# A change to a kernel

A Trainium2 kernel in raw Bass. Each change is traced through the code before it is run; then its result is given, and at the end why.

## The inputs

From the reference program:

~~~python
kernel_name = 'mk_gnn_preln_d2_gnn_r32_90ce99'
~~~

The reference program's inputs, by name, type and shape:

~~~text
x: float32 [3125, 128]
src: int32 [53125]
dst: int32 [53125]
edge_attr_64: float32 [53125, 64]
edge_weight: float32 [53125]
L0_gnn_W_lin: float32 [128, 128]
L0_gnn_b_lin: float32 [128]
L0_gnn_W_edge: float32 [64, 128]
L0_gnn_b_edge: float32 [128]
L1_gnn_W1: float32 [128, 128]
L1_gnn_b1: float32 [128]
L1_gnn_W2: float32 [128, 128]
L1_gnn_b2: float32 [128]
~~~

## The kernel

This version passes the check below. Parts that the changes do not touch are left out, as marked.

~~~python
from contextlib import ExitStack
import concourse.bass as bass
from concourse import mybir
F32 = mybir.dt.float32
BF16 = mybir.dt.bfloat16
I32 = mybir.dt.int32
ALU = mybir.AluOpType
ACT = mybir.ActivationFunctionType
P = 128
BANK = 512
def build_graph_layers(nc, x, src, dst, edge_attr, edge_weight, W_lin, b_lin, W_edge, b_edge,
                       W1, b1, W2, b2, out):
    N, D = x.shape
    E, DE = edge_attr.shape
    T = -(-N // P)
    NP = T * P
    NR = N - (T - 1) * P
    C = -(-E // P)
    ER = E - (C - 1) * P
    K = 4
    PL = C // K
    LROW = K * P
    LR = E - (PL - 1) * LROW
    DX = DE + 2
    NB = -(-NP // BANK)
    EPS = 1e-5
    assert C % K == 0 and PL <= P and D == P and DX <= P
    TC = T + 1
# ... lines 29 to 37 left out
    wmat = nc.dram_tensor("wmat", [NP, NP], F32, kind="Internal").ap()
    with ExitStack() as ctx:
        def sb(name, shape, dt=F32):
            return ctx.enter_context(nc.sbuf_tensor(name, shape, dt))
        def sem(name):
            return ctx.enter_context(nc.semaphore(name))
        def psum(name, shape, dt=F32):
            return ctx.enter_context(nc.psum_tensor(name, shape, dt))
        x_sb = sb("x_sb", [P, T, D])
        z_sb = sb("z_sb", [P, T, D])
        sumT = sb("sumT", [P, NP])
        edge_buf = sb("edge_buf", [P, 2 * T * DX])
        edgeT = edge_buf[:, 0:NP]
# ... lines 51 to 53 left out
        wslot = arena[:, :].rearrange("p (k n) -> p k n", k=4)
# ... lines 55 to 63 left out
        edge_acc = sb("edge_acc", [P, T, DX])
# ... lines 65 to 68 left out
        hslot = sb("hslot", [P, 4, D])
# ... lines 70 to 84 left out
        parts = [scratch[:, q * (NP // 2):(q + 1) * (NP // 2)].bitcast(BF16) for q in range(2)]
# ... lines 86 to 89 left out
        before = sb("before", [P, C])
# ... lines 91 to 99 left out
        erow = sb("erow", [P, 2, DX])
        gath = sb("gath", [P, 2, D])
        msg = sb("msg", [P, 2, D])
        wl = sb("wl", [P, D])
        we = sb("we", [P, D])
        be = sb("be", [P, D])
        w1 = sb("w1", [P, D])
        w2 = sb("w2", [P, D])
        b1s = sb("b1s", [P, D])
        b2s = sb("b2s", [P, D])
        stats = sb("stats", [P, T, 6])
        mv = sb("mv", [P, T, 2])
        std = sb("std", [P, T])
        rstd = sb("rstd", [P, T])
# ... lines 114 to 119 stand in the diff
        x_in = sem("x_in")
        lists_in = sem("lists_in")
        weights_in = sem("weights_in")
        pads_set = sem("pads_set")
# ... lines 124 to 126 left out
        bias_sum = sem("bias_sum")
# ... lines 128 to 145 left out
        ln_std = sem("ln_std")
        z_ready = sem("z_ready")
# ... lines 148 to 164 left out
        edge_added = sem("edge_added")
        row_ready = sem("row_ready")
        parts_ready = sem("parts_ready")
        h_ready = sem("h_ready")
        row_summed = sem("row_summed")
        last_added = sem("last_added")
        last_taken = sem("last_taken")
        w_out = [sem(f"w_out{k}") for k in range(2)]
        w_stored = sem("w_stored")
        edge_t = sem("edge_t")
        w_in = [sem(f"w_in{k}") for k in range(4)]
        w_used = sem("w_used")
        sum_done = sem("sum_done")
# ... lines 178 to 188 stand in the diff
        FIRST = 1
        ZL = T - 1 - FIRST * NSTG
        WEIGHED = range(2, TC, 3)
        BY_ACT = TC - len(WEIGHED)
        STORES = 4
        PIECES = [3, 5, 7, 9, 11, 13, 15, 17, 19, 21, 23, 24]
        PIECE = 6 * BANK // len(PIECES)
        def upper_half(ap):
# ... lines 197 to 202 stand in the diff
        def build_tiles(eng, body):
            for par in range(2):
                body(0, par)
            with eng.Fori(1, T // 2) as tt:
                for par in range(2):
                    body(tt, par)
            body(T // 2, 0)
        @block.sync
        def _(sp):
# ... lines 212 to 221 left out
            sp.dma_start(x_sb[:, 0:T - 1, :], x[0:(T - 1) * P, :].rearrange("(t p) f -> p t f", p=P)).then_inc(x_in, 16)
            sp.wait_ge(pads_set, 6)
            sp.dma_start(x_sb[0:NR, T - 1, :], x[(T - 1) * P:N, :]).then_inc(x_in, 16)
# ... lines 225 to 229 left out
            sp.dma_start(wl[:, :], W_lin).then_inc(weights_in, 16)
            sp.dma_start(w1[:, :], W1).then_inc(weights_in, 16)
            sp.dma_start(w2[:, :], W2).then_inc(weights_in, 16)
            sp.dma_start(we[0:DE, :], W_edge).then_inc(weights_in, 16)
            sp.dma_start(we[DE:DE + 1, :], b_lin.rearrange("(a d) -> a d", a=1)).then_inc(weights_in, 16)
            sp.dma_start(be[DE:DE + 1, :], b_edge.rearrange("(a d) -> a d", a=1)).then_inc(weights_in, 16)
            sp.dma_start(b1s[:, :], b1.rearrange("(a d) -> a d", a=1).broadcast_to([P, D])).then_inc(weights_in, 16)
            sp.dma_start(b2s[:, :], b2.rearrange("(a d) -> a d", a=1).broadcast_to([P, D])).then_inc(weights_in, 16)
            fast = sorted_fits(sp)
            with sp.If(fast):
                def stage_load(unit, k, last=False):
                    row = unit * (UNIT * P) + k * (STG * P)
                    if last:
# ... lines 243 to 245 left out
                        sp.dma_start(stage[0:ER, k, STG - 1, 0:DE], edge_attr[(C - 1) * P:E, :]).then_inc(stage_in[k], 16)
                    else:
                        sp.dma_start(stage[:, k, :, 0:DE],
                                     edge_attr[bass.ds(row, STG * P), :].rearrange("(c p) f -> p c f", p=P)).then_inc(stage_in[k], 16)
                    sp.dma_start(stage[:, k, :, DE:REC],
                                 metaX[:, bass.ds(unit * UNIT + k * STG, STG), :]).then_inc(stage_in[k], 16)
# ... lines 252 to 270 left out
                def load_records(t, par):
                    sp.wait_ge(diag_taken, t + 1)
                    at = records[bass.ds(t * (P * TC), P * TC), :].rearrange("(p j) r -> p j r", p=P)
# ... lines 274 to 276 left out
                with sp.Fori(0, (T - 3) // 2) as tt:
# ... lines 278 to 281 left out
                for k in range(NSTG):
                    sp.wait_ge(scattered[k], (UNITS - 1) * 16 * STG)
                    stage_load(UNITS - 1, k, last=(k == NSTG - 1))
                load_records(T - 3, (T - 3) % 2)
                for k in range(NSTG):
                    sp.wait_ge(scattered[k], UNITS * 16 * STG)
                for t in (T - 2, T - 1):
                    load_records(t, t % 2)
# ... lines 290 to 303 stand in the diff
                sp.wait_ge(gen_consts, 2)
                with sp.Fori(0, HALF - 1) as i:
                    for k in range(2):
                        sp.wait_ge(chunk_done, 2 * i + k + 1)
                        sp.dma_start(erow[:, k, 0:DE], edge_attr[bass.ds(i * (2 * P) + k * P, P), :]).then_inc(erow_in[k], 16)
                sp.wait_ge(chunk_done, C - 1)
                sp.dma_start(erow[:, 0, 0:DE], edge_attr[(C - 2) * P:(C - 1) * P, :]).then_inc(erow_in[0], 16)
                sp.wait_ge(chunk_done, C)
                sp.dma_start(erow[0:ER, 1, 0:DE], edge_attr[(C - 1) * P:E, :]).then_inc(erow_in[1], 16)
# ... lines 313 to 325 stand in the diff
            pool.memset(listI[:, 1, :], N - 1).then_inc(pads_set, 1)
            pool.memset(listF[:, 2, :], 0.0).then_inc(pads_set, 1)
            pool.iota(iotaF[:, :], [[1, P]], base=0, channel_multiplier=0,
                      allow_small_or_imprecise_dtypes=True).then_inc(pool_consts, 1)
# ... lines 330 to 332 left out
            pool.memset(x_sb[:, T - 1, :], 0.0).then_inc(pads_set, 1)
            pool.memset(we[:, :], 0.0).then_inc(pads_set, 1)
# ... lines 335 to 337 left out
            pool.memset(edge_acc[:, :, :], 0.0).then_inc(pool_consts, 1)
            fast = sorted_fits(pool)
            with pool.If(fast):
# ... lines 341 to 345 left out
                def scatter_units(first, end):
                    with pool.Fori(first, end) as n:
                        for k in range(NSTG):
                            pool.wait_ge(stage_in[k], n * 32 + 32)
                            pool.sem_inc(pool_turn, 1)
# ... lines 351 to 362 left out
            with pool.Else():
                pool.iota(iota_n, [[1, NP]], base=0, channel_multiplier=0,
                          allow_small_or_imprecise_dtypes=True).then_inc(gen_consts, 1)
                pool.memset(erow[:, :, :], 1.0).then_inc(gen_consts, 1)
                for r in range(3):
                    pool.wait_ge(table_out, 16 * (r + 1))
                    with pool.Fori(0, HALF) as i:
                        for k in range(2):
                            pool.wait_ge(idx_ready, 2 * i + k + 1 + r * C)
                            pool.wait_ge(msg_ready, 2 * i + k + 1 + r * C)
                            pool.sem_inc(pool_turn, 1)
                            pool.indirect_dma_start(
                                out=gath[:, k, :], out_offset=None, in_=table[:, :],
                                in_offset=bass.IndirectOffsetOnAxis(ap=slotI[:, k, :], axis=0)).then_inc(gath_in[k], 16)
        @block.scalar
# ... lines 378 to 386 stand in the diff
                def weigh(tt, u):
                    s, j = u % 4, u % TC
                    if j in WEIGHED:
                        return
                    act.wait_ge(ohd_ready, tt * (2 * TC) + u + 1)
                    act.activation(ohw[:, s, :], ohs[:, s, :], ACT.Copy,
                                   scale=rec[:, (u // TC) % 2, j, DE + 1:DE + 2]).then_inc(ohw_ready, 1)
                AHEAD = 2
                def take_last(t):
                    act.wait_ge(last_added, t)
                    act.activation(last_row[:, :], work[0][:, 3 * P:4 * P], ACT.Copy).then_inc(last_taken, 1)
                def store_row(tt, par, q):
                    if q == 0:
                        act.wait_ge(row_ready, tt * 2 + (par + 1))
                    cols = slice(q * NP // STORES, (q + 1) * NP // STORES)
                    act.dma_start(wmat[bass.ds(tt * (2 * P) + par * P, P), cols], rows[:, par, 1, cols]).then_inc(w_out[par], 16)
                def tile(tt, par):
                    t = tt * 2 + par
                    first = isinstance(tt, int) and tt == 0 and par == 0
                    before_ = (tt, 0) if par else (tt - 1, 1)
                    for j in range(TC):
# ... lines 408 to 410 left out
                        if j == 0:
                            act.wait_ge(row_summed, t + 1)
                            act.wait_ge(edge_added, t + 1)
                        if j % 4 == 2 and j // 4 < STORES and not first:
                            store_row(*before_, j // 4)
                        if j == TC - 1:
                            if not first:
                                act.wait_ge(w_out[1 - par], before_[0] * (16 * STORES) + 16 * STORES)
                            continue
                        act.wait_ge(built, tt * (2 * TC) + (u + 5))
                        if j == 4 and not first:
                            take_last(tt * 2 + par)
                        act.activation(rows[:, par, :, j * P:(j + 1) * P],
                                       work[j % 2][:, 0:2 * P].rearrange("p (m n) -> p m n", m=2), ACT.Copy)
                        act.activation(edge_row[:, par, j, :], work[j % 2][:, 2 * P:2 * P + DX], ACT.Copy).then_inc(evac, 1)
                for u in range(AHEAD):
                    weigh(0, u)
                build_tiles(act, tile)
                for q in range(STORES):
# ... lines 430 to 468 stand in the diff
            pe.wait_ge(pool_consts, 6)
            pe.wait_ge(lists_f, 2)
            for f in range(3):
                for k in range(K):
                    mm = pe.transpose(acc[:, f * BANK + k * PL:f * BANK + (k + 1) * PL],
                                      listF[0:PL, f, k * P:(k + 1) * P], ident[0:PL, 0:PL])
            mm.then_inc(lists_t, 1)
            pe.wait_ge(oh_src_ready, 1)
            tot = acc[0:T, 7 * BANK:7 * BANK + C]
            for j in range(T):
                mm = pe.matmul(tot, pick[:, T - 1 - j:2 * T - 1 - j], oh_src[:, j, :], start=(j == 0), stop=(j == T - 1))
            mm.then_inc(tot_done, 1)
            G = 5
            pairs = acc[0:G * T, 5 * BANK:5 * BANK + G * T].rearrange("p (c j) -> p c j", c=G)
            src_by_chunk = oh_src.rearrange("p j c -> p c j")
            def count_pairs(lo, hi):
                for q in range(lo, hi):
# ... lines 486 to 498 left out
            mm = pe.matmul(pairs[0:T, 0, :], oh_dst[:, (C - 1) * T:C * T], src_by_chunk[:, C - 1, :],
                           start=False, stop=True, skip_group_check=True)
            mm.then_inc(pairs_done, 1)
            pe.wait_ge(pairs_copied, 1)
            for g in range(G):
                mm = pe.matmul(acc[0:T, 4 * BANK:4 * BANK + T], ident[0:G * T, g * T:(g + 1) * T],
                               cnt[0:G * T, g * T:(g + 1) * T], start=(g == 0), stop=(g == G - 1))
            mm.then_inc(count_done, 1)
# ... lines 507 to 510 left out
            pe.matmul(acc[0:1, 6 * BANK + 64:6 * BANK + 65], bad[:, 2:3], ones_col[:, :], start=True, stop=True).then_inc(bad_done, 1)
            def clear_sums(n, bs):
                for lo, hi in bs:
                    pe.matmul(acc[0:n, lo:hi], zeros[:, 0:n], zeros[:, 0:hi - lo], start=True, stop=False,
                              skip_group_check=True)
            def chunk_sums(r):
                n = DX if r == 0 else P
                clear_sums(n, banks)
                with pe.Fori(0, HALF) as i:
                    for k in range(2):
                        if r == 0:
                            pe.wait_ge(erow_in[k], i * 16 + 16)
                            pe.wait_ge(ew_ready, 2 * i + k + 1)
                            lhs = erow[:, k, :]
                        else:
                            pe.wait_ge(msg_ready, 2 * i + k + 1 + (r - 1) * C + 2)
                            lhs = msg[:, k, :]
                        pe.wait_ge(oh_ready, 2 * i + k + 1 + r * C)
                        for lo, hi in banks:
                            mm = pe.matmul(acc[0:n, lo:hi], lhs, onehot[:, k, lo:hi], start=False, stop=False,
                                           skip_group_check=True)
                        mm.then_inc(chunk_done, 1)
                if r >= 2:
                    for t in range(T):
                        mm = pe.matmul(acc[:, t * P:(t + 1) * P], z_sb[:, t, :], ident[:, :], start=False,
                                       stop=False, skip_group_check=True)
                else:
# ... lines 538 to 543 stand in the diff
                pe.sem_inc(row_summed, 2)
                clear_sums(P, banks[:6])
                pe.wait_ge(parts_ready, 1)
                def sum_piece(t, par, lo, hi, out):
                    for q in range(3):
                        mm = pe.matmul(out, parts[q][:, bass.ds(t * P, P)], upper_half(rows[:, par, 0, lo:hi]),
                                       start=(q == 0 and lo == 6 * BANK), stop=(q == 2 and lo == 6 * BANK),
                                       skip_group_check=True)
                    return mm
                def sum_row(t, par, n):
                    if n == 0:
                        pe.wait_ge(row_ready, t + 1)
                    lo = n * PIECE
                    return sum_piece(t, par, lo, lo + PIECE, acc[:, lo:lo + PIECE])
                def sum_row_last(t, par):
                    return sum_piece(t, par, 6 * BANK, NP, work[0][:, 3 * P:4 * P])
                def chunk(tt, par, j):
# ... lines 561 to 575 left out
                    pe.matmul(b[:, 0:P], upper_half(ohd[:, s, :]), upper_half(ohs[:, s, :]), start=True, stop=True,
                              skip_group_check=True)
                    pe.matmul(b[:, P:2 * P], ohd[:, s, :], ohw[:, s, :], start=True, stop=(j < TC - 1),
                              skip_group_check=True)
                    if j == TC - 1:
                        pe.matmul(b[:, P:2 * P], identB[:, :], identB[:, :], start=False, stop=True, skip_group_check=True)
                    pe.matmul(b[:, 2 * P:2 * P + DX], ohs[:, s, :], rec[:, par, j, 0:DX], start=True, stop=True,
                              skip_group_check=True).then_inc(built, 1)
                def tile(tt, par):
                    for j in range(TC):
                        chunk(tt, par, j)
                        if j in PIECES and not (isinstance(tt, int) and tt == 0 and par == 0):
                            mm = sum_row(tt * 2 + (par - 1), 1 - par, PIECES.index(j))
                            if j == PIECES[-1]:
                                mm.then_inc(row_summed, 1)
                build_tiles(pe, tile)
                for n in range(len(PIECES)):
                    sum_row(T - 1, 0, n)
# ... lines 594 to 675 stand in the diff
            dve.tensor_scalar(triB[:, :], iotaF[:, :], pcol[:, :], None, ALU.is_gt)
            dve.tensor_scalar(pick[:, :], iotaF[:, 0:2 * T - 1], float(T - 1), None, ALU.is_equal)
            dve.tensor_scalar(spread[:, :, :], iotaF[0:T, 0:T].unsqueeze(2).broadcast_to([T, T, P]), pcol[0:T, :], None,
                              ALU.is_equal)
            dve.tensor_scalar(upto[:, :], iotaF[0:T, 0:T], pcol[0:T, :], None, ALU.is_ge)
            dve.tensor_scalar(sel[:, :], pcol[:, :], float(DE + 1), None, ALU.is_equal)
            dve.tensor_scalar(iotaD[:, :], iotaF[:, :], 1.0, None, ALU.add).then_inc(consts, 1)
# ... lines 683 to 686 left out
            for f in range(3):
                last = dve.tensor_copy(metaP[:, f, :].rearrange("p (l k) -> p l k", k=K),
                                       acc[:, f * BANK:f * BANK + K * PL].rearrange("p (k l) -> p l k", k=K))
            link(last)
            S_HI, D_HI, WR, POS, S_LO, D_LO = range(6)
            for f in range(2):
                last = dve.tensor_copy(ti[:, f, :], metaP[:, f, :])
# ... lines 694 to 701 left out
            for j in range(T):
                last = dve.tensor_scalar(oh_src[:, j, :], shiB[:, :], float(j), None, ALU.is_equal)
            last.then_inc(oh_src_ready, 1)
            for t in range(T):
                last = dve.tensor_scalar(oh_dst.rearrange("p (c t) -> p c t", t=T)[:, :, t], dhiB[:, :], float(t), None, ALU.is_equal)
            last.then_inc(oh_dst_ready, 1)
            earlier = [before[:, :], tf[:, S_LO, :]]
            for e in earlier:
                last = dve.memset(e, 0.0)
# ... lines 711 to 721 left out
            for j in range(T):
# ... lines 723 to 725 left out
                last = dve.copy_predicated(earlier[j % 2], oh_src[:, j, :].bitcast(mybir.dt.uint16),
                                           acc[:, (j % 4) * BANK:(j % 4) * BANK + C])
                last.then_inc(rank_taken, 1)
# ... lines 729 to 751 left out
            G = 5
            dve.wait_ge(pairs_done, 1)
            dve.tensor_copy(cnt[0:G * T, :], acc[0:G * T, 5 * BANK:5 * BANK + G * T]).then_inc(pairs_copied, 1)
# ... lines 755 to 759 left out
            dve.tensor_reduce(rowsum[:, :], acc[0:T, 4 * BANK:4 * BANK + T], mybir.AxisListType.X, ALU.add).then_inc(rowsum_ready, 1)
            link(dve.scalar_tensor_tensor(out=cnt[0:T, 0:T], in0=ident[0:T, 0:T], scalar=-float(P),
                                          in1=acc[0:T, 4 * BANK:4 * BANK + T], op0=ALU.mult, op1=ALU.add))
            link(dve.tensor_reduce(bad[0:T, 1:2], cnt[0:T, 0:T], mybir.AxisListType.X, ALU.max))
            link(dve.tensor_scalar(bad[0:T, 1:2], bad[0:T, 1:2], -float(P), 0.0, ALU.add, ALU.max))
            link(dve.tensor_tensor(bad[:, 2:3], bad[:, 0:1], bad[:, 1:2], ALU.add))
            dve.wait_ge(cum_done, 1)
            link(dve.memset(unitI[:, :], FIRST))
            link(dve.tensor_scalar(unitF[:, :], acc[0:1, 6 * BANK:6 * BANK + T], float(UNIT * P - 1),
                                   float(FIRST * UNIT * P), ALU.add, ALU.max))
# ... lines 770 to 772 left out
            link(dve.tensor_scalar(unitI[:, T + 1:T + 2], unitI[:, ZT:ZT + 1], 1, 0, ALU.subtract, ALU.max))
            dve.tensor_scalar(unitF[:, 0:1], unitI[:, T - 3:T - 2], float(UNITS - 2), None, ALU.is_gt)
            link(dve.tensor_scalar(unitF[:, 1:2], unitI[:, T - 2:T - 1], float(UNITS - 1), None, ALU.is_gt))
            for k in range(2):
                link(dve.tensor_tensor(bad[0:1, 2:3], bad[0:1, 2:3], unitF[:, k:k + 1], ALU.add))
            dve.tensor_tensor(bad[:, 2:3], bad[:, 2:3], bad[:, 3:4], ALU.add).then_inc(bad_ready, 1)
# ... lines 779 to 785 stand in the diff
            def take_slots(n, i, k):
                dve.tensor_copy(slotF[:, k, :], metaP[:, :, bass.ds(2 * i + k, 1)].rearrange("p f a -> p (f a)")).then_inc(ew_ready, 1)
            def one_hot(k):
                dve.tensor_scalar(onehot[:, k, :], iota_n, slotF[:, k, 0:1], None, ALU.is_equal).then_inc(oh_ready, 1)
            def weigh_rows(r):
                with dve.Fori(0, HALF) as i:
                    for k in range(2):
                        n = 2 * i + k + 1
                        dve.wait_ge(chunk_done, n + (r + 1) * C)
                        take_slots(n, i, k)
                        dve.tensor_copy(slotI[:, k, :], metaP[:, 1, bass.ds(2 * i + k, 1)]).then_inc(idx_ready, 1)
                        dve.wait_ge(ew_ready, n + (r + 1) * C)
                        one_hot(k)
                        dve.wait_ge(gath_in[k], i * 16 + 16 + r * HALF * 16)
                        dve.tensor_scalar(msg[:, k, :], gath[:, k, :], ones_col[:, :] if r == 0 else slotF[:, k, 2:3],
                                          None, ALU.mult).then_inc(msg_ready, 1)
            fast = sorted_fits(dve)
            with dve.If(fast):
                dve.memset(sumT[:, 6 * BANK:NP], 0.0)
# ... lines 805 to 812 stand in the diff
                dve.sem_inc(last_added, 1)
                def one_hots(tt, u):
                    par, j, s = (u // TC) % 2, u % TC, u % 4
# ... lines 816 to 819 left out
                    dve.tensor_scalar(ohd[:, s, :], iotaD[:, :], r[:, DE + 3:DE + 4], None, ALU.is_equal)
                    ins = dve.tensor_scalar(ohs[:, s, :], iotaF[:, :], r[:, DE + 2:DE + 3], None, ALU.is_equal)
                    if j in WEIGHED:
                        ins = dve.tensor_scalar(ohw[:, s, :], iotaF[:, :], r[:, DE + 2:DE + 3], r[:, DE + 1:DE + 2],
                                                ALU.is_equal, ALU.mult)
                    ins.then_inc(ohd_ready, 1)
                AHEAD = 3
                def tile(tt, par):
                    t = tt * 2 + par
                    for j in range(TC):
                        u = par * TC + j
                        first = isinstance(tt, int) and tt == 0 and par == 0
# ... lines 832 to 842 left out
                    dve.tensor_tensor(dst_, dst_, b[:, 0:2 * P].rearrange("p (m n) -> p m n", m=2),
                                      ALU.add).then_inc(row_ready, 1)
                    at = edge_acc[:, bass.ds(t, 1), :].rearrange("p a f -> p (a f)")
                    dve.wait_ge(edge_added, t + 2)
                    dve.tensor_tensor(at, at, b[:, 2 * P:2 * P + DX], ALU.add).then_inc(diag_taken, 1)
                def add_edges(t, par, second):
                    part = slice(T // 2, T) if second else slice(0, T // 2)
                    if not second:
                        dve.wait_ge(diag_taken, t + 3)
                    ins = dve.tensor_tensor(edge_acc[:, part, :], edge_acc[:, part, :], edge_row[:, par, part, :], ALU.add)
                    if second:
                        ins.then_inc(edge_added, 1)
                def add_last(t):
                    dve.wait_ge(last_taken, t + 1)
                    dve.tensor_tensor(sumT[:, 6 * BANK:NP], sumT[:, 6 * BANK:NP], last_row[:, :],
                                      ALU.add).then_inc(last_added, 1)
                for u in range(AHEAD):
                    one_hots(0, u)
# ... lines 861 to 866 stand in the diff
                dve.wait_ge(gen_consts, 2)
                with dve.Fori(0, HALF) as i:
                    for k in range(2):
                        dve.wait_ge(chunk_done, 2 * i + k + 1)
                        take_slots(0, i, k)
                        dve.tensor_copy(erow[:, k, DE + 1:DX], metaP[:, 2, bass.ds(2 * i + k, 1)])
                        dve.wait_ge(ew_ready, 2 * i + k + 1)
# ... lines 874 to 907 stand in the diff
    import numpy as _np
    import concourse.bacc as _bacc
    from concourse import mybir as _mybir
# ... lines 911 to 921 left out
~~~

## The check

Each version is built for the chip and then run in the instruction-level simulator with its race detector on. The run must end, and the outputs must be finite and agree with the reference within bounds. A version can fail by a data race, a semaphore race, a deadlock, NaN or inf, wrong values, a read of memory that it has not written, or a refusal by the build. The simulator fills memory that was never written with NaN and refuses most reads of bytes that still belong to an earlier tile.

## Change 1, to the kernel above

~~~diff
--- before.py
+++ after.py
@@ -114,6 +114,7 @@
         deg = sb("deg", [P, T])
         degpos = sb("degpos", [P, T])
         dinv = sb("dinv", [P, T])
+        coef = sb("coef", [P, 2, T])
         sel = sb("sel", [P, 1])
         acc = psum("acc", [P, 8 * BANK])
         work = [acc[:, (6 + q) * BANK:(7 + q) * BANK] for q in range(2)]
@@ -178,11 +179,17 @@
         sum_copied = sem("sum_copied")
         deg_done = sem("deg_done")
         proj_done = sem("proj_done")
+        proj_read = sem("proj_read")
+        stats_taken = sem("stats_taken")
+        coef_ready = sem("coef_ready")
+        z_bank = sem("z_bank")
         deg_safe = sem("deg_safe")
         deg_sqrt = sem("deg_sqrt")
         out_ready = sem("out_ready")
         out_done = sem("out_done")
         dve_chain = sem("dve_chain")
+        fast_chain = sem("fast_chain")
+        general_chain = sem("general_chain")
         pool_turn = sem("pool_turn")
         HALF = C // 2
         ZT = T // 2 + 1
@@ -197,6 +204,17 @@
             return ap.bitcast(BF16).rearrange("p (n h) -> p n h", h=2)[:, :, 1]
         banks = [(b * BANK, min(NP, (b + 1) * BANK)) for b in range(NB)]
         block = ctx.enter_context(nc.Block())
+        def group(g):
+            return range(4 * g, min(T, 4 * g + 4))
+        def weight_tiles(eng, body):
+            body(0, 0)
+            with eng.Fori(0, (T - 5) // 4) as q:
+                for c in range(1, 5):
+                    body(q, c)
+            for c in range((T - 5) // 4 * 4 + 1, T):
+                body(0, c)
+        def slot_of(r, c):
+            return (c + r * T) % 4
         def sorted_fits(eng):
             eng.wait_ge(flag_ready, 1)
             return eng.value_load(flagI[0:1, 0:1], min_val=0, max_val=1)
@@ -290,14 +308,11 @@
                 sp.wait_ge(w_stored, 1)
                 sp.wait_ge(sum_done, 1)
                 for r in range(2):
-                    if r:
-                        sp.wait_ge(w_used, T + 4)
-                    with sp.Fori(0, T // 4) as q:
-                        for k in range(4):
-                            sp.wait_ge(w_used, q * 4 + (k + 1 + r * T))
-                            sp.dma_start(wslot[:, k, :], wmat[bass.ds(q * (4 * P) + k * P, P), :]).then_inc(w_in[k], 16)
-                    sp.wait_ge(w_used, (r + 1) * T)
-                    sp.dma_start(wslot[:, 0, :], wmat[(T - 1) * P:T * P, :]).then_inc(w_in[0], 16)
+                    def load_weights(q, c):
+                        k = slot_of(r, c)
+                        sp.wait_ge(w_used, q * 4 + (c + 1 + r * T))
+                        sp.dma_start(wslot[:, k, :], wmat[bass.ds(q * (4 * P) + c * P, P), :]).then_inc(w_in[k], 16)
+                    weight_tiles(sp, load_weights)
             with sp.Else():
                 for z, n in zip(zeros_out, (ZT, ZL - ZT)):
                     sp.wait_ge(z, 16 * n)
@@ -313,13 +328,17 @@
                 for r in range(3):
                     sp.wait_ge(z_ready, r + 1)
                     if r:
-                        sp.wait_ge(sum_done, r + 1)
+                        sp.wait_ge(sum_done, (r + 1) * NB)
                     sp.dma_start(table.rearrange("(t p) f -> p t f", p=P), z_sb[:, :, :]).then_inc(table_out, 16)
                     sp.wait_ge(table_out, 16 * (r + 1))
-            sp.wait_ge(out_ready, 1)
-            sp.dma_start(out[0:(T - 1) * P, :].rearrange("(t p) f -> p t f", p=P), z_sb[:, 0:T - 1, :]).then_inc(out_done, 16)
-            sp.dma_start(out[(T - 1) * P:N, :], z_sb[0:NR, T - 1, :]).then_inc(out_done, 16)
-            sp.wait_ge(out_done, 32)
+            for g in range(NB):
+                sp.wait_ge(out_ready, g + 1)
+                lo, hi = group(g)[0], group(g)[-1] + 1
+                if hi == T:
+                    sp.dma_start(out[(T - 1) * P:N, :], z_sb[0:NR, T - 1, :]).then_inc(out_done, 16)
+                else:
+                    sp.dma_start(out[lo * P:hi * P, :].rearrange("(t p) f -> p t f", p=P), z_sb[:, lo:hi, :]).then_inc(out_done, 16)
+            sp.wait_ge(out_done, 16 * NB)
         @block.gpsimd
         def _(pool):
             pool.memset(listI[:, 0, :], -1).then_inc(pads_set, 1)
@@ -378,9 +397,9 @@
         def _(act):
             act.wait_ge(ln_var, 1)
             act.activation(std[:, :], std[:, :], ACT.Sqrt).then_inc(ln_std, 1)
-            def copy_sums(done, dstT, n):
-                act.wait_ge(sum_done, done)
-                for lo, hi in banks:
+            def copy_sums(r, dstT, n):
+                for b, (lo, hi) in enumerate(banks):
+                    act.wait_ge(sum_done, r * NB + b + 1)
                     act.activation(dstT[0:n, lo:hi], acc[0:n, lo:hi], ACT.Copy).then_inc(sum_copied, 1)
             fast = sorted_fits(act)
             with act.If(fast):
@@ -430,39 +449,42 @@
                     store_row(T // 2, 0, q)
                 act.wait_ge(row_summed, T + 2)
                 take_last(T)
-                copy_g0 = 6
                 act.wait_ge(sum_done, 1)
-                for lo, hi in banks[:copy_g0]:
-                    act.activation(sumT[:, lo:hi], acc[:, lo:hi], ACT.Copy).then_inc(sum_copied, 1)
-                act.wait_ge(w_out[0], 16 * STORES * (T // 2 + 1))
-                act.sem_inc(w_stored, 1)
-                for g in range(-(-T // 4)):
-                    n = min(4, T - 4 * g)
+                for g, (lo, hi) in enumerate(banks):
+                    if g < NB - 1:
+                        act.activation(sumT[:, lo:hi], acc[:, lo:hi], ACT.Copy).then_inc(sum_copied, 1)
                     act.wait_ge(edge_t, g + 1)
-                    act.activation(edgeT[0:DX, g * BANK:g * BANK + n * P], work[g % 2][0:DX, 0:n * P],
-                                   ACT.Copy).then_inc(sum_copied, 1)
-                act.sem_inc(sum_copied, 2 * NB - copy_g0 - -(-T // 4))
+                    act.activation(edgeT[0:DX, lo:hi], work[g % 2][0:DX, 0:hi - lo], ACT.Copy).then_inc(sum_copied, 1)
+                    if g == 1:
+                        act.wait_ge(w_out[0], 16 * STORES * (T // 2 + 1))
+                        act.sem_inc(w_stored, 1)
+                act.wait_ge(sum_copied, 2 * NB - 1)
+                act.sem_inc(sum_copied, 1)
             with act.Else():
-                copy_sums(1, edgeT, DX)
-                copy_sums(2, sumT, P)
+                copy_sums(0, edgeT, DX)
+                copy_sums(1, sumT, P)
             act.wait_ge(deg_safe, 1)
             act.activation(degpos[:, :], deg[:, :], ACT.Sqrt).then_inc(deg_sqrt, 1)
             act.wait_ge(ln_var, 2)
             act.activation(std[:, :], std[:, :], ACT.Sqrt).then_inc(ln_std, 1)
             for r in range(2):
                 with act.If(fast):
-                    act.wait_ge(z_ready, r + 2)
-                    if r:
-                        act.wait_ge(w_used, T + 4)
-                    def copy_z(t, k, n):
-                        act.wait_ge(w_used, n)
-                        act.activation(hslot[:, k, :], z_sb[:, bass.ds(t, 1), :].rearrange("p a f -> p (a f)"),
-                                       ACT.Copy).then_inc(h_ready, 1)
-                    with act.Fori(0, T // 4) as q:
-                        for k in range(4):
-                            copy_z(q * 4 + k, k, q * 4 + (k + 1 + r * T))
-                    copy_z(T - 1, 0, (r + 1) * T)
-                copy_sums(3 + r, sumT, P)
+                    def scale_rows(q, c):
+                        k, t = slot_of(r, c), q * 4 + c
+                        act.wait_ge(w_used, t + (1 + r * T))
+                        if r == 0:
+                            act.activation(hslot[:, k, :], row_of(x_sb, t), ACT.Relu, bias=coef[:, 1, bass.ds(t, 1)],
+                                           scale=coef[:, 0, bass.ds(t, 1)]).then_inc(h_ready, 1)
+                        else:
+                            act.wait_ge(z_bank, q + (c // 4 + 1))
+                            act.activation(hslot[:, k, :], row_of(z_sb, t), ACT.Relu,
+                                           scale=dinv[:, bass.ds(t, 1)]).then_inc(h_ready, 1)
+                    def row_of(a, t):
+                        return a[:, bass.ds(t, 1), :].rearrange("p a f -> p (a f)")
+                    if r == 0:
+                        act.wait_ge(coef_ready, 1)
+                    weight_tiles(act, scale_rows)
+                copy_sums(2 + r, sumT, P)
         @block.tensor
         def _(pe):
             pe.wait_ge(consts, 1)
@@ -538,6 +560,15 @@
                     mm = pe.matmul(acc[0:n, NP - P:NP], zeros[:, 0:n], zeros[:, 0:P], start=False, stop=False,
                                    skip_group_check=True)
                 mm.then_inc(sum_done, 1)
+                pe.wait_ge(sum_done, r * NB + 1)
+                pe.sem_inc(sum_done, NB - 1)
+            def project(r, g):
+                for t in group(g):
+                    cols = slice(t * P, (t + 1) * P)
+                    mm = pe.matmul(acc[:, cols], sumT[:, cols], (wl, w1, w2)[r][:, :], start=True, stop=(r > 0))
+                    if r == 0:
+                        mm = pe.matmul(acc[:, cols], edgeT[0:DX, cols], we[0:DX, :], start=False, stop=True)
+                mm.then_inc(proj_done, 1)
             fast = sorted_fits(pe)
             with pe.If(fast):
                 pe.sem_inc(built, 4)
@@ -594,82 +625,79 @@
                 pe.wait_ge(evac, T * T)
                 sum_row_last(T - 1, 0).then_inc(row_summed, 1)
                 pe.wait_ge(row_summed, T + 2)
-                pe.sem_inc(sum_done, 1)
-                pe.wait_ge(edge_added, T + 2)
-                for g in range(-(-T // 4)):
-                    if g == 0:
-                        pe.wait_ge(last_added, T + 1)
+                pe.sem_inc(sum_done, 2 * NB)
+                pe.sem_inc(w_used, 4)
+                pe.wait_ge(weights_in, 16 * 8)
+                pe.wait_ge(bias_sum, 1)
+                def turn_edges(g):
                     if g >= 2:
-                        pe.wait_ge(sum_copied, 6 + g - 1)
-                    for t in range(4 * g, min(T, 4 * g + 4)):
+                        pe.wait_ge(sum_copied, 2 * g - 2)
+                    for t in group(g):
                         mm = pe.transpose(work[g % 2][0:DX, (t % 4) * P:(t % 4 + 1) * P], edge_acc[:, t, :], ident[:, :])
                     mm.then_inc(edge_t, 1)
-                pe.wait_ge(edge_t, -(-T // 4))
-                pe.sem_inc(sum_done, 1)
+                pe.wait_ge(edge_added, T + 2)
+                pe.wait_ge(last_added, T + 1)
+                turn_edges(0)
+                for g in range(NB):
+                    if g + 1 < NB:
+                        turn_edges(g + 1)
+                    pe.wait_ge(sum_copied, min(2 * g + 2, 2 * NB - 1))
+                    project(0, g)
             with pe.Else():
                 chunk_sums(0)
                 pe.wait_ge(sum_copied, NB)
                 chunk_sums(1)
-            pe.wait_ge(sum_copied, 2 * NB)
-            for t in range(T):
-                mm = pe.matmul(acc[:, 7 * BANK + t:7 * BANK + t + 1], edgeT[0:DX, t * P:(t + 1) * P], sel[0:DX, :],
-                               start=True, stop=True)
-            mm.then_inc(deg_done, 1)
-            pe.wait_ge(weights_in, 16 * 8)
-            pe.wait_ge(bias_sum, 1)
-            for r in range(3):
-                if r:
+                pe.wait_ge(sum_copied, 2 * NB)
+                for t in range(T):
+                    mm = pe.matmul(acc[:, 7 * BANK + t:7 * BANK + t + 1], edgeT[0:DX, t * P:(t + 1) * P], sel[0:DX, :],
+                                   start=True, stop=True)
+                mm.then_inc(deg_done, 1)
+                pe.wait_ge(weights_in, 16 * 8)
+                pe.wait_ge(bias_sum, 1)
+                for g in range(NB):
+                    project(0, g)
+            for r in range(1, 3):
+                with pe.If(fast):
+                    def weigh_tile(q, c):
+                        k, t = slot_of(r - 1, c), q * 4 + c
+                        before_ = (r - 1) * len(range(k, T, 4))
+                        pe.wait_ge(w_in[k], q * 16 + 16 * (c // 4 + 1 + before_))
+                        pe.wait_ge(h_ready, t + (1 + (r - 1) * T))
+                        for b, (lo, hi) in enumerate(banks):
+                            first = isinstance(q, int) and t == 0
+                            if first:
+                                pe.wait_ge(proj_read, (r - 1) * NB + b + 1)
+                            mm = pe.matmul(acc[:, lo:hi], hslot[:, k, :], wslot[:, k, lo:hi], start=first,
+                                           stop=False, skip_group_check=True)
+                            if isinstance(q, int) and t == T - 1:
+                                mm.then_inc(sum_done, 1)
+                        if not (isinstance(q, int) and t == T - 1):
+                            mm.then_inc(w_used, 1)
+                        else:
+                            pe.wait_ge(sum_done, (r + 2) * NB)
+                            pe.sem_inc(w_used, 1)
+                    weight_tiles(pe, weigh_tile)
+                with pe.Else():
+                    pe.wait_ge(proj_read, r * NB)
                     pe.wait_ge(z_ready, r + 1)
-                    with pe.If(fast):
-                        if r == 1:
-                            pe.sem_inc(w_used, 4)
-                        clear_sums(P, banks)
-                        def w_tile(k, w_at, h_at):
-                            pe.wait_ge(w_in[k], w_at)
-                            pe.wait_ge(h_ready, h_at)
-                            for lo, hi in banks:
-                                mm = pe.matmul(acc[:, lo:hi], hslot[:, k, :], wslot[:, k, lo:hi], start=False,
-                                               stop=False, skip_group_check=True)
-                            return mm
-                        with pe.Fori(0, T // 4) as q:
-                            for k in range(4):
-                                w_tile(k, q * 16 + (16 + (r - 1) * 16 * (T // 4 + (k == 0))),
-                                       q * 4 + (k + 1 + (r - 1) * T)).then_inc(w_used, 1)
-                        mm = w_tile(0, 16 * r * (T // 4 + 1), r * T)
-                        mm.then_inc(w_used, 1)
-                        pe.wait_ge(w_used, r * T + 4)
-                        pe.sem_inc(sum_done, 1)
-                    with pe.Else():
-                        chunk_sums(r + 1)
-                    pe.wait_ge(sum_copied, (r + 2) * NB)
-                w = (wl, w1, w2)[r]
-                for t in range(T):
-                    cols = slice(t * P, (t + 1) * P)
-                    mm = pe.matmul(acc[:, cols], sumT[:, cols], w[:, :], start=True, stop=(r > 0))
-                    if r == 0:
-                        mm = pe.matmul(acc[:, cols], edgeT[0:DX, cols], we[0:DX, :], start=False, stop=True)
-                mm.then_inc(proj_done, 1)
+                    chunk_sums(r + 1)
+                for g in range(NB):
+                    pe.wait_ge(sum_copied, (r + 1) * NB + g + 1)
+                    project(r, g)
         @block.vector
         def _(dve):
-            chain = [0]
-            def link(ins):
-                chain[0] += 1
-                ins.then_inc(dve_chain, 1)
-                dve.wait_ge(dve_chain, chain[0])
+            def chained(done):
+                count = [0]
+                def link(ins):
+                    count[0] += 1
+                    ins.then_inc(done, 1)
+                    dve.wait_ge(done, count[0])
+                return link
+            link, link_fast, link_general = chained(dve_chain), chained(fast_chain), chained(general_chain)
             def wide(col):
                 return col.unsqueeze(2).broadcast_to([P, T, D])
-            def layer_norm_relu(r):
-                for t in range(T):
-                    last = dve.bn_stats(stats[:, t, :], x_sb[:, t, :])
-                link(last)
-                for t in range(T):
-                    last = dve.bn_aggr(mv[:, t, :], stats[:, t, :])
-                link(last)
+            def variances():
                 dve.tensor_scalar(std[:, :], mv[:, :, 1], EPS, None, ALU.add).then_inc(ln_var, 1)
-                dve.wait_ge(ln_std, r + 1)
-                link(dve.reciprocal(rstd[:, :], std[:, :]))
-                link(dve.tensor_tensor(z_sb[:, :, :], x_sb[:, :, :], wide(mv[:, :, 0]), ALU.subtract))
-                link(dve.tensor_tensor(z_sb[:, :, :], z_sb[:, :, :], wide(rstd[:, :]), ALU.mult))
             dve.wait_ge(pool_consts, 2)
             dve.tensor_scalar(ident[:, :], iotaF[:, :], pcol[:, :], None, ALU.is_equal)
             dve.tensor_scalar(identB[:, :], iotaF[:, :], pcol[:, :], None, ALU.is_equal)
@@ -779,7 +807,17 @@
             dve.wait_ge(bad_done, 1)
             dve.tensor_scalar(flagI[:, :], acc[0:1, 6 * BANK + 64:6 * BANK + 65], 0.0, None, ALU.is_equal).then_inc(flag_ready, 1)
             dve.wait_ge(x_in, 32)
-            layer_norm_relu(0)
+            for t in range(T):
+                last = dve.bn_stats(stats[:, t, :], x_sb[:, t, :])
+            link(last)
+            for t in range(T):
+                last = dve.bn_aggr(mv[:, t, :], stats[:, t, :])
+            link(last)
+            variances()
+            dve.wait_ge(ln_std, 1)
+            link(dve.reciprocal(rstd[:, :], std[:, :]))
+            link(dve.tensor_tensor(z_sb[:, :, :], x_sb[:, :, :], wide(mv[:, :, 0]), ALU.subtract))
+            link(dve.tensor_tensor(z_sb[:, :, :], z_sb[:, :, :], wide(rstd[:, :]), ALU.mult))
             dve.tensor_scalar(z_sb[:, :, :], z_sb[:, :, :], 0.0, None, ALU.max).then_inc(z_ready, 1)
             dve.wait_ge(weights_in, 16 * 8)
             dve.tensor_tensor(we[DE:DE + 1, :], we[DE:DE + 1, :], be[DE:DE + 1, :], ALU.add).then_inc(bias_sum, 1)
@@ -805,8 +843,8 @@
                 dve.wait_ge(z_ready, 1)
                 rowsF = z_sb[:, :, :].rearrange("p t f -> p (t f)")
                 for q in range(2):
-                    link(dve.tensor_copy(parts[q], rowsF))
-                    link(dve.tensor_tensor(rowsF, rowsF, parts[q], ALU.subtract))
+                    link_fast(dve.tensor_copy(parts[q], rowsF))
+                    link_fast(dve.tensor_tensor(rowsF, rowsF, parts[q], ALU.subtract))
                 dve.tensor_copy(parts[2], rowsF).then_inc(parts_ready, 1)
                 dve.sem_inc(diag_taken, 2)
                 dve.sem_inc(edge_added, 2)
@@ -861,6 +899,8 @@
                 build_tiles(dve, tile)
                 for second in range(2):
                     add_edges(T - 1, 0, second)
+                dve.wait_ge(edge_added, T + 2)
+                link_fast(dve.tensor_scalar(deg[:, :], edge_acc[:, :, DE + 1], 1.0, None, ALU.add))
                 add_last(T - 1)
             with dve.Else():
                 dve.sem_inc(chunk_done, 2)
@@ -874,34 +914,66 @@
                         one_hot(k)
                 dve.sem_inc(msg_ready, 2)
                 weigh_rows(0)
-            dve.wait_ge(deg_done, 1)
-            link(dve.tensor_scalar(deg[:, :], acc[:, 7 * BANK:7 * BANK + T], 1.0, None, ALU.add))
+                dve.wait_ge(deg_done, 1)
+                link_general(dve.tensor_scalar(deg[:, :], acc[:, 7 * BANK:7 * BANK + T], 1.0, None, ALU.add))
             link(dve.tensor_scalar(dinv[:, :], deg[:, :], 0.0, None, ALU.is_gt))
             dve.tensor_scalar(deg[:, :], deg[:, :], 1e-30, None, ALU.max).then_inc(deg_safe, 1)
+            def proj(g):
+                lo, hi = banks[g]
+                return acc[:, lo:hi].rearrange("p (t f) -> p t f", f=D)
+            def of(a, g):
+                return a[:, group(g)[0]:group(g)[-1] + 1, :]
+            for g in range(NB + 1):
+                if g < NB:
+                    dve.wait_ge(proj_done, g + 1)
+                    dve.scalar_tensor_tensor(out=of(x_sb, g), in0=proj(g), scalar=0.0, in1=of(x_sb, g),
+                                             op0=ALU.max, op1=ALU.add).then_inc(proj_read, 1)
+                if g:
+                    dve.wait_ge(proj_read, g)
+                    for t in group(g - 1):
+                        last = dve.bn_stats(stats[:, t, :], x_sb[:, t, :])
+                    last.then_inc(stats_taken, 1)
+                if g > 1:
+                    dve.wait_ge(stats_taken, g - 1)
+                    for t in group(g - 2):
+                        dve.bn_aggr(mv[:, t, :], stats[:, t, :])
+            dve.wait_ge(stats_taken, NB)
+            for t in group(NB - 1):
+                last = dve.bn_aggr(mv[:, t, :], stats[:, t, :])
+            link(last)
+            variances()
             dve.wait_ge(deg_sqrt, 1)
             link(dve.reciprocal(degpos[:, :], degpos[:, :]))
             link(dve.tensor_tensor(dinv[:, :], dinv[:, :], degpos[:, :], ALU.mult))
-            for r in range(3):
-                if r:
-                    with dve.If(1 - fast):
-                        weigh_rows(r)
-                dve.wait_ge(proj_done, r + 1)
-                proj = acc[:, 0:NP].rearrange("p (t f) -> p t f", f=D)
-                if r == 0:
-                    link(dve.scalar_tensor_tensor(out=x_sb[:, :, :], in0=proj, scalar=0.0, in1=x_sb[:, :, :],
-                                                  op0=ALU.max, op1=ALU.add))
-                    layer_norm_relu(1)
-                    link(dve.tensor_scalar(z_sb[:, :, :], z_sb[:, :, :], 0.0, None, ALU.max))
-                    dve.tensor_tensor(z_sb[:, :, :], z_sb[:, :, :], wide(dinv[:, :]), ALU.mult).then_inc(z_ready, 1)
-                    continue
-                bias = (b1s, b2s)[r - 1][:, :].unsqueeze(1).broadcast_to([P, T, D])
-                link(dve.tensor_tensor(z_sb[:, :, :], proj, wide(dinv[:, :]), ALU.mult))
-                link(dve.tensor_tensor(z_sb[:, :, :], z_sb[:, :, :], bias, ALU.add))
-                if r == 1:
-                    link(dve.tensor_scalar(z_sb[:, :, :], z_sb[:, :, :], 0.0, None, ALU.max))
-                    dve.tensor_tensor(z_sb[:, :, :], z_sb[:, :, :], wide(dinv[:, :]), ALU.mult).then_inc(z_ready, 1)
-                else:
-                    dve.tensor_tensor(z_sb[:, :, :], z_sb[:, :, :], x_sb[:, :, :], ALU.add).then_inc(out_ready, 1)
+            dve.wait_ge(ln_std, 2)
+            link(dve.reciprocal(rstd[:, :], std[:, :]))
+            link(dve.tensor_tensor(coef[:, 0, :], rstd[:, :], dinv[:, :], ALU.mult))
+            dve.scalar_tensor_tensor(out=coef[:, 1, :], in0=mv[:, :, 0], scalar=-1.0, in1=coef[:, 0, :],
+                                     op0=ALU.mult, op1=ALU.mult).then_inc(coef_ready, 1)
+            with dve.If(1 - fast):
+                dve.wait_ge(coef_ready, 1)
+                link_general(dve.tensor_tensor(z_sb[:, :, :], x_sb[:, :, :], wide(coef[:, 0, :]), ALU.mult))
+                link_general(dve.tensor_tensor(z_sb[:, :, :], z_sb[:, :, :], wide(coef[:, 1, :]), ALU.add))
+                dve.tensor_scalar(z_sb[:, :, :], z_sb[:, :, :], 0.0, None, ALU.max).then_inc(z_ready, 1)
+                weigh_rows(1)
+            bias = (b1s[:, :].unsqueeze(1).broadcast_to([P, T, D]), b2s[:, :].unsqueeze(1).broadcast_to([P, T, D]))
+            def scale_back(r, g):
+                dve.wait_ge(proj_done, r * NB + g + 1)
+                dve.tensor_tensor(of(z_sb, g), proj(g), dinv[:, group(g)[0]:group(g)[-1] + 1].unsqueeze(2)
+                                  .broadcast_to([P, len(group(g)), D]), ALU.mult).then_inc(proj_read, 1)
+                dve.wait_ge(proj_read, r * NB + g + 1)
+            for g in range(NB):
+                scale_back(1, g)
+                dve.tensor_tensor(of(z_sb, g), of(z_sb, g), of(bias[0], g), ALU.add).then_inc(z_bank, 1)
+            with dve.If(1 - fast):
+                dve.wait_ge(z_bank, NB)
+                link_general(dve.tensor_scalar(z_sb[:, :, :], z_sb[:, :, :], 0.0, None, ALU.max))
+                dve.tensor_tensor(z_sb[:, :, :], z_sb[:, :, :], wide(dinv[:, :]), ALU.mult).then_inc(z_ready, 1)
+                weigh_rows(2)
+            link(dve.tensor_tensor(x_sb[:, :, :], x_sb[:, :, :], bias[1], ALU.add))
+            for g in range(NB):
+                scale_back(2, g)
+                dve.tensor_tensor(of(z_sb, g), of(z_sb, g), of(x_sb, g), ALU.add).then_inc(out_ready, 1)
 _INS = ['x', 'src', 'dst', 'edge_attr_64', 'edge_weight', 'L0_gnn_W_lin', 'L0_gnn_b_lin', 'L0_gnn_W_edge',
         'L0_gnn_b_edge', 'L1_gnn_W1', 'L1_gnn_b1', 'L1_gnn_W2', 'L1_gnn_b2']
 def kernel(**inputs):
~~~

### Trace

1. The diff, in order.
- New SBUF `coef` [P, 2, T], 8T bytes per partition.
- New semaphores `proj_read`, `stats_taken`, `coef_ready`, `z_bank`, `fast_chain`, `general_chain`.
- Helpers `group`, `weight_tiles`, `slot_of`.
- SP: weight loads follow `weight_tiles`; the table wait becomes (r+1)*NB; output leaves per bank.
- ACT: `copy_sums` waits per bank; the fast path interleaves sumT and edgeT copies; `scale_rows` replaces `copy_z`.
- PE: `project` per bank, `turn_edges`, `w_used` raised early, `weigh_tile` with start=True and per-bank `sum_done`.
- DVE: three chain counters, deg from `edge_acc`, banked statistics, `coef`, `scale_back`, banked output.

2. Sizes. `sumT[:, 6 * BANK:NP]` takes `last_row`, a P-wide slice, so NP = 3072+128 = 3200, T = 25, NB = 7, TC = 26. `group(6)` = {24}; the other groups hold four tiles. `weight_tiles`: body(0,0) gives t=0; Fori(0,5) with c=1..4 gives t=1..20; the tail c=21..24. Every tile appears once.

3. Slots. With n = t + 25r, the slot is n%4, and q*4 does not alter it. Loads and `scale_rows` wait w_used >= n+1. PE starts it at 4 and adds one per tile, so n+1 means tile n-4 is finished. First trips n=0..3: values 1..4, met by `pe.sem_inc(w_used, 4)`. n=25: value 26, after tile 21, slot 1, matching (0+25)%4=1. The last tile of a round waits `sum_done` 21 and then adds its one, giving 29. The increment is not early, since all its matmuls have completed.

4. w_in. PE waits 16*(q + c//4 + 1 + before_). Round 1, t=20 (q=4, c=4): slot 0, 16*6=96, the sixth load of slot 0. Round 2, t=0: slot 1, before_ = len(1,5,..,21)=6, value 112, the seventh load. Round 2, t=3: slot 0, before_=7, value 128, the eighth. All agree. One load per slot is in flight, because the next needs the tile's use.

5. Loads now start much earlier: `w_used` used to rise only after z_ready 2. Can a load overwrite part of `arena` still in use? SP waits `w_stored` and `sum_done`. ACT raises w_stored at g==1 after edge_t >= 2, and PE reached edge_t only after `pe.wait_ge(edge_added, T + 2)` and `last_added` T+1. The final edge_row reads and last_row read are therefore over, and sum_done says the row sums are over. w_out[0] is awaited for 13 stores times 64, w_out[1] inside tile (12,0). The later transposes read `edge_acc`, its own tensor. The full arena layout is left out; the printed users all close.

6. Fast-path projection. ACT's sum_copied numbering: sumT bank g is 2g+1, edgeT g is 2g+2 for g<6, edgeT 6 is 13. `turn_edges(g)` waits 2g-2, the copy of g-2 from the same work bank: g=2 waits 2, g=6 waits 10. `project(0, g)` waits min(2g+2, 13): 2, 8 at g=3, 12 at g=5, 13 at g=6. Project 6 writes bank 6 after ACT read it (13). Turn 6 writes bank 6 before project 5, in bank 5. No cycle: turn g+1 needs only copies of g-1. edgeT probably shares bytes with edge_row; edge_added T+2 precedes edge_t, so that use is also over.

7. Does the extra sem_inc upset later counts? After 13 ACT adds one: 14. Round 1 copies give 15..21, and PE waits (1+1)*7+g+1 = 15+g. Round 2 gives 22..28, with 22+g awaited. sum_done: 14 at once, then 21, then 28; copy_sums(2) waits 15+b, copy_sums(3) 22+b. These match.

8. PSUM reuse. The first tile waits proj_read (r-1)*7+b+1, then start=True in bank b. DVE gives 7 in the first pass, 14 after scale_back(1, .). The first bank-b matmul waits for exactly the DVE read of bank b. ACT copies bank b only after the last tile's matmul into bank b; PE then writes other banks, so no bank is shared. In `project`, each start clears the bank's bits, but the previous column group has finished both its matmuls; the Trainium skill's PSUM page says only bits are cleared, not data.

9. sumT reuse: ACT's next copy waits on sum_done of a later matmul, and the TensorE page has matmuls completing in order, so project's reads are done.

10. DVE statistics. g=0: x_sb group 0, proj_read 1. g=1: group 1, wait proj_read 1, bn_stats group 0. g=2: wait stats_taken 1, aggregate group 0. g=7: wait proj_read 7, stats group 6, wait stats_taken 6, aggregate group 5. Then wait 7, aggregate group 6, link. Every same-engine read after write has a semaphore. `variances` follows the link.

11. deg. The old matmul picked edgeT row DE+1; that is `edge_acc[:, :, DE + 1]`, shape [P, T]. The wait edge_added T+2 precedes it, and link_fast completes it. fast_chain: 4 then 5; general_chain is counted only on the general branch. dve_chain's printed links outside the branches run on both.

12. Algebra. relu((x-mean)*rstd)*dinv equals relu(coef0*x+coef1), with coef1 = -mean*coef0 and dinv >= 0. Round 2: relu(z)*dinv = relu(z*dinv). coef0 is linked before coef1 reads it, and coef_ready follows coef1. dinv is final before coef_ready and z_bank. Scale and bias are [P,1] SBUF operands, legal on ScalarE; their offsets come from registers in the loop, and the builder's handling of that is not printed. `row_of` is defined before its first call.

13. Overwrites. scale_rows r=1 waits z_bank t//4+1: t=20 gives 4+1+1=6, group 5. scale_back(2, g) writes z_sb after proj_done 14+g+1, behind every h_ready. The x_sb bias add comes after proj_done 14, behind all 25 ACT reads of x_sb. The z_sb values consumed by `parts` are never needed again on the fast path.

14. Output. out_ready g+1 releases tiles 4g..4g+3; g=6 has hi==T and stores NR rows. The total is 16*7. Values: proj*dinv + (x + b2), as before.

15. General path. chunk_sums raises sum_done by 1, waits, then 6: 7, 14, 21, 28. Table waits 14 and 21, z_ready 2 and 3 follow. proj_read 7 and 14 precede clears. deg_done is raised before project and read from bank 7. No gap.

16. Weighing: no fault was found. The riskiest new access is the early DMA into `wslot`, closed by ACT's waits on `w_out` before `act.sem_inc(w_stored, 1)` and by SP's waits on `w_stored` and `sum_done`. What remains is the unseen arena layout and the register-offset scale and bias operands. The forecast is that it passes.

Verdict before the run: it passes the check (chance of passing: 83 in 100).

### Result

The version passed the check.

## Why change 1 passed

A near version failed with a semaphore race:

~~~text
SemaphoreRace: Activation (I-1806) increments semaphore 172:sum_copied from 13 to 14 and is not ordered after PE (I-3496)'s wait for it >= 12, which can be met by Activation (I-1801) (incremented it to 11), Activation (I-1803) (incremented it to 12) and also by Activation (I-1801) (incremented it to 11) and this update: on hardware the wait may pass after either.
~~~

From that version to this one (the hunks that bear on the fault; 7 others are left out):

~~~diff
--- before.py
+++ after.py
@@ -457,4 +459,5 @@
                         act.wait_ge(w_out[0], 16 * STORES * (T // 2 + 1))
                         act.sem_inc(w_stored, 1)
+                act.wait_ge(sum_copied, 2 * NB - 1)
                 act.sem_inc(sum_copied, 1)
             with act.Else():
~~~

Most fragile is ACT's padding of `sum_copied` after the interleaved copies. With NB = 7, the counts are sumT bank g at 2g+1 and edgeT bank g at 2g+2 for g < 6, then edgeT bank 6 at 13. PE's wait for >= 12 stands before `project(0, 5)`, which reads `edgeT` bank 5.

The near version went straight from the last copy to `act.sem_inc(sum_copied, 1)`. The message says that PE's wait for 12 can be met by I-1801's 11 plus this update. By the counts, that would be without edgeT bank 5's copy (likely I-1803), so PE could read it unfinished.

The rule comes from the message and from the Trainium skill's PSUM page: a sequencer-only increment may fire while earlier engine instructions are still in flight. The page puts a completion increment on the producing engine instruction itself, or on a drain instruction for a standalone barrier.

`act.wait_ge(sum_copied, 2 * NB - 1)` holds the bare increment until all 13 copies have counted. Every first-round PE wait, at most 13, is then met by copies alone, and 14 remains as the base for later rounds. The passing run shows the race gone in the simulator; chip behaviour was not run.

The trace in hindsight. Step 7 covers the deciding place with correct counts, but its "After 13 ACT adds one: 14" never quotes the wait or asks whether a bare increment could pass unfinished copies. Step 3 asked that question of PE's `w_used`, and step 16 named the early `wslot` load as the main risk instead.

A slip, in step 5: "13 stores times 64". There are 13 even rows with four stores each, 52 stores; 13 times 64 is right for the semaphore.

Steps 5 and 6 leaned on the left-out arena layout and on "probably shares bytes". Step 12 left the register-offset scale and bias open. The pass settles for the simulator that these build and run on the path taken.

To carry over. When a bare `sem_inc` pads a semaphore that engine instructions also increment, check, for each consumer's wait that does not count the bare increment, that the bare increment is ordered after that wait or after the increments the wait counts, as it is when the same engine first waits for the full count of those instructions; otherwise a consumer's intermediate wait can pass before its data is written.
